# A change to a kernel

A Trainium2 kernel in raw Bass. Each change is traced through the code before it is run; then its result is given, and at the end why.

## The inputs

From the reference program:

~~~python
kernel_name = 'mk_metaformer_d1_conv_nchw256_r2_3d605d'
~~~

The reference program's inputs, by name, type and shape:

~~~text
x: float32 [16, 128, 32, 32]
L0_conv_m1_Win: float32 [2048, 1024]
L0_conv_m1_convw: float32 [1024, 1, 4]
L0_conv_m1_convb: float32 [1024]
L0_conv_m1_Wx: float32 [68, 1024]
L0_conv_m1_Wdt: float32 [1024, 64]
L0_conv_m1_bdt: float32 [1024]
L0_conv_m1_Alog: float32 [1024, 2]
L0_conv_m1_D: float32 [1024]
L0_conv_m1_Wout: float32 [1024, 1024]
L0_conv_m2_Win: float32 [2048, 1024]
L0_conv_m2_convw: float32 [1024, 1, 4]
L0_conv_m2_convb: float32 [1024]
L0_conv_m2_Wx: float32 [68, 1024]
L0_conv_m2_Wdt: float32 [1024, 64]
L0_conv_m2_bdt: float32 [1024]
L0_conv_m2_Alog: float32 [1024, 2]
L0_conv_m2_D: float32 [1024]
L0_conv_m2_Wout: float32 [1024, 1024]
L0_conv_ln1_g: float32 [1024]
L0_conv_ln1_b: float32 [1024]
L0_conv_ln2_g: float32 [1024]
L0_conv_ln2_b: float32 [1024]
L0_conv_W_mid: float32 [128, 128]
L0_conv_W_spa: float32 [1024, 1024]
L0_conv_b_spa: float32 [1024]
L0_conv_W_res: float32 [128, 128]
L0_ffn_W_gat: float32 [128, 16]
L0_ffn_att_src: float32 [4, 4]
L0_ffn_att_dst: float32 [4, 4]
L0_ffn_b_gat: float32 [16]
L0_ffn_ln_gamma: float32 [16]
L0_ffn_ln_beta: float32 [16]
L0_ffn_W1: float32 [4, 128, 256]
L0_ffn_b1: float32 [4, 256]
L0_ffn_W2: float32 [4, 256, 128]
L0_ffn_b2: float32 [4, 128]
L0_ffn_edge_index: int32 [2, 524288]
~~~

## The kernel

This version passes the check below. Parts that the changes do not touch are left out, as marked.

~~~python
from contextlib import ExitStack
import concourse.bass as bass
from concourse import mybir
ALU = mybir.AluOpType
ACT = mybir.ActivationFunctionType
AX = mybir.AxisListType
F32 = mybir.dt.float32
BF16 = mybir.dt.bfloat16
I32 = mybir.dt.int32
P = 128
LOG_P = 7
B, C, S = 16, 128, 1024
# ... lines 13 to 19 left out
M = B * S
LOG_M = 14
NE = 524288
BINS = M // P
# ... lines 24 to 29 left out
KF = 1 << LOG_F
# ... lines 31 to 38 left out
FR = 64
# ... lines 40 to 46 left out
    def __init__(self, eng, sem, base=0):
        self.eng, self.sem, self.base, self.n = eng, sem, base, 0
# ... lines 49 to 64 left out
    plan = []
    for k in range(1, LOG_E + 1):
        if k >= LOG_F:
            plan.append((FLIP, LOG_F - 1, k - LOG_F))
        if k > LOG_F:
            plan.append((TURN, LOG_F - 1, 0))
            plan += [(UP, LOG_F - 1, b) for b in range(k - LOG_F - 1, -1, -1)]
            plan += [(UP, LOG_F - 1 if b < LOG_F - 1 else b - 1, b) for b in range(LOG_F - 1, LOG_P - 1, -1)]
            plan.append((TURN, LOG_F - 1, 0))
        for b in range((LOG_P if k > LOG_F else k) - 1, -1, -1):
            plan.append((BOTH, k, b) if k < LOG_F else (UP, LOG_F - 1 if b < LOG_F - 1 else b - 1, b))
    return plan
def sides(keys, s, b, half):
    r = 1 << b
    if s > b:
        at = keys.rearrange("p (n s m b r) -> p n s m b r", s=2, m=1 << (s - b - 1), b=2, r=r)
        return [at[:, :, half, :, x, :] for x in range(2)]
    at = keys.rearrange("p (b s r) -> p b s r", b=2, s=2)
    return [at[:, x, half, :] for x in range(2)]
NI = 2 * NQ
NJ = KC * NI
SCAN_AT = 9
OUT_AT = 18
UNITS = 6
STEPS = KC * (NI - 1) + OUT_AT + (4 * KC - 1) // UNITS + 3
PRE_TICKS = 5
TICKS = 3
PACKETS = 7
# ... lines 93 to 98 stand in the diff
CH = QW // P
def image_end(n):
    return KC * (n // 4) + OUT_AT + (KC * (n % 4) + KC - 1) // UNITS
def sort_places(plan):
    stages, groups = {}, {}
    tick, turn, last = 0, 0, None
    def place(n):
        return (n // PRE_TICKS - B, n % PRE_TICKS) if n < B * PRE_TICKS else divmod(n - B * PRE_TICKS, TICKS)
    for n, (kind, _, _) in enumerate(plan):
        if kind == TURN:
            t, q = last
            first = PACKETS * (t + 1) + TURN_LAG[min(q, TICKS - 1)]
            for g in range(KF // QW):
                groups[divmod(first + g, PACKETS)] = (turn, g)
            turn += 1
            tick = B * PRE_TICKS + TICKS * (t + 2) + (1 if q >= TICKS - 1 else 0)
        elif kind == FLIP:
            stages.setdefault(last, []).append(n)
        else:
            last = place(tick)
            stages.setdefault(last, []).append(n)
            tick += 1
    return stages, groups
def unit_chunks(t, y):
    s, d = divmod(t - OUT_AT, KC)
    at = UNITS * d + UNITS // 3 * y
    return [4 * KC * s + u for u in range(at, at + UNITS // 3) if u < 4 * KC and 0 <= s < NI]
def program(nc, a, stop=99):
# ... lines 127 to 129 left out
    def sem(name):
        return ctx.enter_context(nc.semaphore(name))
# ... lines 132 to 134 left out
    with ctx:
        stage = ctx.enter_context(ExitStack())
        def sb(name, shape, dt, where=None):
            return (where or ctx).enter_context(nc.sbuf_tensor(name, shape, dt))
        def ps(name, shape, dt, where=None):
            return (where or ctx).enter_context(nc.psum_tensor(name, shape, dt))
        sorted_d, first_d, len_d, sums_d, r_d, sz_d, xt_d, v_d, tab_d = (
            scr[k] for k in ("sorted", "first", "len", "sums", "r", "sz", "xt", "v", "tab"))
# ... lines 143 to 150 left out
        row_pos = sb("row_pos", [P, 1], F32)
        b_pos = sb("b_pos", [P, 1], F32)
        bin_key = sb("bin_key", [P, 4], I32)
        rounds_i = sb("rounds_i", [1, 1], I32)
# ... lines 155 to 167 left out
        with ExitStack() as st, nc.Block() as block:
            w = [{k: a[f"m{m}_{k}"] for k in ("WinT", "convw", "convb", "WxT", "WdtT", "bdt", "Alog", "D", "WoutT")}
                 for m in (1, 2)]
            keys = [sb(f"keys{n}", [P, KF], F32, st) for n in range(2)]
# ... lines 172 to 199 left out
            part_i = sb("part_i", [P, 1], I32, st)
            gray_i = sb("gray_i", [P, 1], I32, st)
            bit_i = sb("bit_i", [P, 8], I32, st)
# ... lines 203 to 205 left out
            row_i = sb("row_i", [P, 3], I32, st)
# ... lines 207 to 209 left out
            slots_i = sb("slots_i", [1, 1], I32, st)
# ... lines 211 to 223 left out
            raw = [act[:, 2].rearrange("p k n -> p (k n)").bitcast(I32),
                   xT[:, 1].rearrange("p k n -> p (k n)").bitcast(I32)]
# ... lines 226 to 228 left out
            s_stored, s_first, s_rowi, s_len, s_lend = (
                first_sem(n) for n in ("s_stored", "s_first", "s_rowi", "s_len", "s_lend"))
# ... lines 231 to 297 left out
            spare = keys[1 - keys_in(len(plan))]
# ... lines 299 to 303 left out
            pad = w_in[0:1, 0, 4, :].bitcast(I32)
            @block.sync
            def _(sp):
# ... lines 307 to 382 left out
                for t in range(STEPS):
# ... lines 384 to 406 left out
                        for x in range(2):
                            sp.wait_ge(s_xos[x], 16 * 2 * (s - NQ + 1))
                        load_xt(s)
                    if t == KC * NQ + 1:
                        sp.wait_ge(s_dtm, dt_use(KC * (NQ - 1), -1) + 1)
                        load_x(1)
                    n = outs_at.get(t - 1)
                    if n is not None and n < B:
                        sp.wait_ge(s_xo, n + 1)
                        sp.dma_start(xt_d[NQ + n // 4].rearrange("p k (i c) -> p i k c", i=4)[:, n % 4],
                                     xo[n % 2].rearrange("p (k c) -> p k c", k=KC)).then_inc(s_xos[n % 2], 16)
                        if n == B - 1:
                            sp.wait_ge(s_sn, B)
                            load_ln(1)
                    elif n is not None:
                        sp.wait_ge(s_v, n - B + 1)
                        sp.dma_start(v_d[n - B], xo[n % 2]).then_inc(s_vst[n % 2], 16)
                    n = rests_at.get(t)
                    if n is not None:
                        i = n - B
                        if i >= 2:
                            sp.wait_ge(s_vst[n % 2], 16 * (i // 2))
                        else:
                            sp.wait_ge(s_xos[n % 2], 16 * B // 2)
                        sp.dma_start(xo[n % 2], r_d[i]).then_inc(s_rx[n % 2], 16)
                    load_in(2 * t + 4)
                    for c in unit_chunks(t, 2):
# ... lines 434 to 441 stand in the diff
                                     last[:].bitcast(I32)).then_inc(s_stored, 16)
                        with nc.allow_non_contiguous_dma(reason="one key of a row"):
                            sp.dma_start(first_d[:, :], last[:, 0:1]).then_inc(s_first, 16)
                        sp.wait_ge(s_first, 16)
                        sp.wait_ge(s_mz, NJ)
                        sp.dma_start(firsts, first_d[:, :].rearrange("p o -> o p").partition_broadcast(P)
                                     .rearrange("p o n -> p (o n)")).then_inc(s_first, 16)
                    if t == search + 3:
                        sp.wait_ge(s_len, 1)
                        with nc.allow_non_contiguous_dma(reason="three places of a row"):
                            sp.dma_start(len_d[:, :].rearrange("o p -> p o"), ends_f[:]).then_inc(s_lend, 16)
                        sp.wait_ge(s_lend, 16)
                        sp.dma_start(len_row, len_d[:, :].rearrange("(x o) p -> x o p", x=1)).then_inc(s_lend, 16)
                for x in range(2):
                    sp.wait_ge(s_vst[x], 16 * B // 2)
                sp.wait_ge(s_lend, 32)
            @block.gpsimd
            def _(g):
                g.memset(ident[:], 0.0).then_inc(s_const, 1)
                g.memset(eps5[:], 1e-5)
                g.memset(eps6[:], 1e-6)
                for x in range(2):
                    g.memset(padded[x][:], 0.0)
                g.iota(part_i[:], pattern=[[0, 1]], base=0, channel_multiplier=1)
                g.wait_ge(s_const, 1)
                g.affine_select(out=ident[:], in_=ident[:], compare_op=ALU.not_equal, fill=1.0, base=0,
                                pattern=[[-1, P]], channel_multiplier=1).then_inc(s_const, 1)
# ... lines 469 to 475 stand in the diff
                                         bass.IndirectOffsetOnAxis(ap=row_i[:, x:x + 1], axis=0)).then_inc(s_rows, 16)
                g.wait_ge(s_rows, 48)
            @block.tensor
            def _(t_):
                def turn(place):
                    if place in groups:
                        n, g = groups[place]
                        old = keys[keys_in(turns[n])]
                        t_.wait_ge(s_cmp, half_done(turns[n], g // (GB // 2)))
                        t_.wait_ge(s_tev, n * GB + g)
                        for k in range(QW // P):
                            last = t_.transpose(turn_ps[:, k * P:(k + 1) * P],
                                                old[:, g * QW + k * P:g * QW + (k + 1) * P], ident[:])
                        last.then_inc(s_turn, 1)
                def transposed(b):
                    if b < B:
                        t_.wait_ge(s_px[b % 2], 16 * (b // 2 + 1))
                        t_.wait_ge(s_xs, b)
                        for k in range(KC):
                            last = t_.transpose(out_ps[:, k // 4, (k % 4) * P:(k % 4 + 1) * P],
                                                xin[b % 2][:, k * P:(k + 1) * P], ident[:])
                        last.then_inc(s_pt, 1)
                def in_part(j, z, half):
                    n = 2 * j + z
                    s = j // KC
                    if not half:
                        t_.wait_ge(s_win[n % WIN], 16 * (n // WIN + 1))
# ... lines 503 to 522 left out
                def spread(s, b):
                    t_.wait_ge(s_dte, dt_use(KC * s, b))
                    t_.matmul(dt_ps[:], ident[0:XD, DTR + b:DTR + b + 1].to_broadcast([XD, P]), dbl[:],
# ... lines 526 to 549 left out
                for b in range(B):
                    t_.wait_ge(s_xs, b + 1)
                    t_.wait_ge(s_pa, b)
                    for h in range(HALF):
# ... lines 554 to 556 left out
                        last = t_.matmul(out_ps[:, 2 + h], ident[0:1, 0:1].to_broadcast([1, P]), b_spa[:, h * QW:(h + 1) * QW],
# ... lines 558 to 609 left out
            def _(s_):
                def turned(place):
                    if place in groups:
                        n, g = groups[place]
                        new = keys[1 - keys_in(turns[n])]
# ... lines 615 to 756 left out
            def _(v):
# ... lines 758 to 781 left out
                def sort_stage(n):
                    kind, s, b = plan[n]
                    x = keys_in(n)
                    for half in range(2):
# ... lines 786 to 791 left out
                        if kind != FLIP:
                            compare(keys[x][:], keys[1 - x][:], s, b, half, kind == BOTH and half == 1)
                        else:
                            part = keys[x][:, half * KF // 2:(half + 1) * KF // 2]
                            v.tensor_scalar(part, part, sign[:, b:b + 1], None, ALU.mult).then_inc(s_cmp, 1)
# ... lines 797 to 893 left out
                first = keys[0][:]
                high = keys[1][:].bitcast(I32)
                v.wait_ge(s_edges, 32)
                ck(v.tensor_scalar(first, src_i, 0.0, float(M), ALU.is_lt, ALU.mult))
                v.tensor_scalar(high, dst_i, LOG_M, None, ALU.logical_shift_right)
                ck(v.tensor_tensor(first, src_i, first, ALU.add))
                v.tensor_scalar(dst_i, dst_i, M - 1, None, ALU.bitwise_and)
                ck(v.tensor_scalar(high, high, 1.0, None, ALU.min))
                ck(v.scalar_tensor_tensor(out=dst_i, in0=high, scalar=float(M), in1=dst_i, op0=ALU.mult, op1=ALU.max))
                v.scalar_tensor_tensor(out=high, in0=first, scalar=float(M - 1), in1=high, op0=ALU.is_ge, op1=ALU.max)
                ck(v.tensor_scalar(src_i, first, float(M - 1), 0.0, ALU.min, ALU.max))
                ck(v.tensor_scalar(first.bitcast(I32), dst_i, KEY_DST, KEY_BIAS | KEY_EDGE, ALU.logical_shift_left,
                                   ALU.bitwise_or))
                ck(v.tensor_tensor(first.bitcast(I32), first.bitcast(I32), src_i, ALU.bitwise_or))
                ck(v.tensor_scalar(dst_i, dst_i, KEY_LAST, LAST_KEY, ALU.logical_shift_left, ALU.bitwise_or))
                v.copy_predicated(first, high, dst_i.bitcast(F32)).then_inc(s_keys, 1)
# ... lines 910 to 918 left out
                for t in range(STEPS):
# ... lines 920 to 938 left out
                    if t == search + 2:
# ... lines 940 to 946 left out
                        ck(v.scalar_tensor_tensor(out=ends_f[:], in0=row_f[:], scalar=float(KF), in1=n_in[:],
                                                  op0=ALU.mult, op1=ALU.add))
                        v.sem_inc(s_len, 1)
                        v.tensor_copy(row_pos[:], ends_f[:, 0:1])
                        ck(v.tensor_copy(b_pos[:], ends_f[:, 1:2]))
                    if t == search + 5:
# ... lines 953 to 956 left out
                        ck(v.tensor_scalar(len_f[:, 1], len_f[:, 1], float(-P), None, ALU.add))
                        ck(v.tensor_reduce(len_max[:], len_f.rearrange("x o p -> x (o p)"), AX.X, ALU.max))
                        ck(v.tensor_scalar(slots_i[:], len_max[:], float(P + 1 + 2 * FR - 1), None, ALU.add))
                        ck(v.tensor_scalar(slots_i[:], slots_i[:], LOG_2FR, None, ALU.logical_shift_right))
                        ck(v.tensor_copy(len_max[:], slots_i[:]))
                        ck(v.tensor_scalar(rounds_i[:], len_max[:], float(PAIRS + 1), float(PAIRS), ALU.max,
# ... lines 963 to 966 left out
        n_last = sb("n_last", [P, BINS], F32)
        dst_n = sb("dst_n", [P, BINS, HEADS], F32)
# ... lines 969 to 1102 left out
                    op = v.tensor_tensor(w_att[:, n].rearrange("p h e -> p (h e)"), w_row[:, 0:H16], att[:, n, :], ALU.mult)
                ck(op)
                v.tensor_reduce(w_row[:, H16:ROW].rearrange("p (n h) -> p n h", n=2), w_att[:], AX.X,
                                ALU.add).then_inc(s_wt, 1)
                statistics(0)
                for b in range(B):
                    statistics(b + 1)
                    table(b - 1)
                table(B - 1)
            @block.scalar
            def _(s):
                def normalise(b):
                    if b < B:
                        s.wait_ge(s_st, b + 1)
                        s.wait_ge(s_sh, b)
                        s.activation(std8[:], mean8[:, b % 2, :, 1], ACT.Sqrt, bias=eps5[:, 0:1]).then_inc(s_std, 1)
                        s.wait_ge(s_sh, b + 1)
                        if b >= 2:
                            s.wait_ge(s_bk, b - 1)
                        for k in range(KC):
                            last = s.activation(normed[:, b % 2, k, :], tok_ps[:, b % 2, k, :], ACT.Identity,
                                                bias=bias8[:, b % 2, k:k + 1], scale=scale8[:, b % 2, k:k + 1])
                        last.then_inc(s_norm, 1)
                normalise(0)
                for b in range(B):
                    s.wait_ge(s_bk, b + 1)
                    s.activation(tok_t[:, b, :], chan_ps[:].rearrange("p k n -> p (k n)"), ACT.Copy).then_inc(s_tk, 1)
                    normalise(b + 1)
# ... lines 1131 to 1136 stand in the diff
        s_fall = sem("s_fall")
        s_fell = sem("s_fell")
        s_w = sem("s_w")
        s_packed = sem("s_packed")
        s_block = sem("s_block")
        s_app = sem("s_app")
        s_reset = sem("s_reset")
        s_free = sem("s_free")
        s_turned = sem("s_turned")
        s_copied = sem("s_copied")
        s_under = sem("s_under")
        s_mw = sem("s_mw")
        s_hid = sem("s_hid")
        s_gelu = sem("s_gelu")
        s_yp = sem("s_yp")
        s_yc = sem("s_yc")
        s_yst = [sem(f"s_yst{n}") for n in range(SLOTS)]
        with ExitStack() as st, nc.Block() as block:
            F1 = FR + 1
            edge_k = sb("edge_k", [P, FR], I32, st)
            merge_k = [sb(f"merge_k{n}", [P, FR], F32, st) for n in range(2)]
            back = sb("back", [P, FR], F32, st)
            lo_cap = sb("lo_cap", [P, 1], F32, st)
            sum_at = sb("sum_at", [P, 1], F32, st)
            sum_cap = sb("sum_cap", [P, 1], F32, st)
            bin_f = sb("bin_f", [P, 1], F32, st)
            node_i = sb("node_i", [P, FR], I32, st)
            loop_k = sb("loop_k", [P, FR], I32, st)
            edge_i = sb("edge_i", [P, FR], I32, st)
            n_edge = sb("n_edge", [P, 1], F32, st)
            next_lo = sb("next_lo", [P, 1], F32, st)
            key_at = sb("key_at", [P, 1], I32, st)
# ... lines 1169 to 1177 stand in the diff
            is_loop = sb("is_loop", [P, FR], F32, st)
            got = sb("got", [P, 2, FR, ROW], F32, st)
            by_value = sb("by_value", [P, ROW, FR], F32, st)
            hold0 = sb("hold0", [P, HEADS, F1], F32, st)
            hold1 = sb("hold1", [P, HEADS, F1], F32, st)
            a_dst = sb("a_dst", [P, HEADS, F1], F32, st)
            sink = sb("sink", [P, HEADS, F1], F32, st)
            logit = sb("logit", [P, HEADS, F1], F32, st)
            peak = sb("peak", [P, HEADS, F1], F32, st)
            fall = sb("fall", [P, HEADS, FR], F32, st)
            under = sb("under", [P, HEADS, FR], F32, st)
            keep_ps = ps("keep_ps", [P, 3 * QW], F32, st)
            keep = keep_ps[:, 0:SUMS * F1].rearrange("p (h e f) -> p h e f", h=HEADS, e=EXP + 1)
            add = sb("add", [P, HEADS, EXP + 1, F1], F32, st)
            run = sb("run", [P, OUTS, F1], F32, st)
            dist_f = sb("dist_f", [P, FR], F32, st)
            dist = sb("dist", [P, FR], I32, st)
            moved = sb("moved", [P, FR], I32, st)
            hop_ps = ps("hop_ps", [P, QW], I32, st)
            hop = hop_ps[:, 0:LOG_FR * FR].rearrange("p (b f) -> p b f", f=FR)
            b_mark = hop_ps[:, LOG_FR * FR:QW]
            one_f = sb("one_f", [P, FR], F32, st)
            sums = sb("sums", [P, 2, FR, OUTS], F32, st)
            w1 = sb("w1", [P, EXP, D2], F32, st)
            w2 = sb("w2", [P, EXP, FH, P], F32, st)
            b1 = sb("b1", [P, EXP, FH], F32, st)
            b2 = sb("b2", [1, EXP, P], F32, st)
# ... lines 1205 to 1211 left out
            def rounds(eng):
                return eng.value_load(rounds_i[0:1, 0:1], min_val=1, max_val=((NE + P + 2 * FR) >> LOG_2FR) - PAIRS)
# ... lines 1214 to 1231 left out
            def _(t):
# ... lines 1233 to 1243 left out
                for n in range(NQ_ALL * EXP):
# ... lines 1245 to 1248 left out
                    t.matmul(y_ps[:, n % 2], ident[0:1, 0:1].to_broadcast([1, P]),
                             b2[:, e, :].unsqueeze(1).to_broadcast([1, QW // P, P]), start=True, stop=False)
                    t.wait_ge(s_gelu, n + 1)
                    for c in range(QW // P):
                        for f in range(FH):
                            last = t.matmul(y_ps[:, n % 2, c * P:(c + 1) * P], hid[:, n % 2, f, c * P:(c + 1) * P],
                                            w2[:, e, f, :], start=False,
                                            stop=(c == QW // P - 1 and f == FH - 1))
                    last.then_inc(s_yp, 1)
            @block.gpsimd
            def _(g):
                g.iota(back[:], pattern=[[-1, FR]], base=FR - 1, channel_multiplier=0,
                       allow_small_or_imprecise_dtypes=True)
                g.iota(bin_f[:], pattern=[[0, 1]], base=0, channel_multiplier=P,
                       allow_small_or_imprecise_dtypes=True)
                g.iota(lo_cap[:], pattern=[[0, 1]], base=P, channel_multiplier=P,
                       allow_small_or_imprecise_dtypes=True)
                g.iota(sum_cap[:], pattern=[[0, 1]], base=TR - FR, channel_multiplier=TR,
                       allow_small_or_imprecise_dtypes=True)
                g.iota(b_node[:], pattern=[[1, BINS]], base=0, channel_multiplier=BINS)
                g.memset(n_last[:], 0.0)
                g.memset(hold0[:], 0.0)
                g.memset(a_dst[:], 0.0)
                g.memset(sink[:], -BIG)
                g.memset(peak[:], 0.0)
                g.memset(one_f[:], 1.0)
                g.memset(run[:], 0.0)
                g.memset(sums[:, 1], 0.0).then_inc(s_block, 1)
                g.memset(sums[:, 0], 0.0).then_inc(s_gc, 1)
                g.sem_inc(s_free, 1)
# ... lines 1279 to 1287 stand in the diff
                                             bass.IndirectOffsetOnAxis(ap=src_at[:, y, t:t + 1], axis=0))\
                            .then_inc(s_got[y], 16)
                def append(y):
                    g.indirect_dma_start(sums_d[:, :], bass.IndirectOffsetOnAxis(ap=out_at[:, y, 0:1], axis=0),
# ... lines 1292 to 1320 stand in the diff
                                       ALU.bitwise_or))
                    ck(v.tensor_tensor(loop_k[:], loop_k[:], node_i[:], ALU.bitwise_or))
                    ck(v.scalar_tensor_tensor(out=merge_k[0][:], in0=edge_k[:].bitcast(F32),
                                              scalar=bin_key[:, 3:4].bitcast(F32), in1=loop_k[:].bitcast(F32),
                                              op0=ALU.min, op1=ALU.min))
                    for n, b in enumerate(range(LOG_FR - 1, -1, -1)):
                        old, new = (merge_k[(n + x) % 2][:].rearrange("p (m b r) -> p m b r", b=2, r=1 << b)
                                    for x in range(2))
                        v.tensor_tensor(new[:, :, 0], old[:, :, 0], old[:, :, 1], ALU.min)
                        ck(v.tensor_tensor(new[:, :, 1], old[:, :, 0], old[:, :, 1], ALU.max))
                    merged = merge_k[LOG_FR % 2][:].bitcast(I32)
                    v.tensor_scalar(src_at[:, y], merged, M - 1, None, ALU.bitwise_and)
                    ck(v.tensor_scalar(edge_i[:], merged, LOG_M, 1, ALU.logical_shift_right, ALU.bitwise_and))
                    ck(v.tensor_copy(is_edge[:, y], edge_i[:]))
                    ck(v.tensor_reduce(n_edge[:], is_edge[:, y], AX.X, ALU.add))
# ... lines 1336 to 1347 stand in the diff
                        ck(v.tensor_reduce(n_same[:, n:n + part], same[:], AX.X, ALU.add))
                    ck(v.tensor_tensor(n_last[:], n_last[:], n_same[:], ALU.add))
                def spread(x, n):
                    return x.unsqueeze(1).to_broadcast([P, n, FR])
                def compute(ck, y):
                    row = by_value[:]
                    v.tensor_scalar(is_loop[:], is_edge[:, y], -1.0, 1.0, ALU.mult, ALU.add)
                    v.tensor_copy(hold0[:, :, 1:F1], spread(is_edge[:, y], HEADS))
                    v.tensor_copy(logit[:, :, 0:1], peak[:, :, FR:F1])
                    v.tensor_copy(add_r[:, :, 0:1], run[:, 0:SUMS, FR:F1])
                    v.tensor_copy(hold1[:, :, 0:1], a_dst[:, :, FR:F1])
                    ck(v.tensor_tensor_scan(dist_f[:], one_f[:], is_edge[:, y], 0.0, ALU.mult, ALU.add))
                    v.tensor_scalar(sink[:, :, 1:F1], spread(is_loop[:], HEADS), -BIG, None, ALU.mult)
                    ck(v.tensor_tensor(dist[:], dist_f[:], is_loop[:], ALU.mult))
                    for b in range(LOG_FR):
                        d = 1 << b
                        ck(v.tensor_scalar(hop[:, b], dist[:], b, 1, ALU.logical_shift_right, ALU.bitwise_and))
                        if b + 1 < LOG_FR:
                            ck(v.tensor_tensor(moved[:], dist[:], hop[:, b], ALU.mult), wait_apart)
                            ck(v.tensor_tensor(dist[:], dist[:], moved[:], ALU.subtract), wait_apart)
                            ck(v.tensor_tensor(dist[:, 0:FR - d], dist[:, 0:FR - d], moved[:, d:FR], ALU.add))
                    v.wait_ge(s_turned, 1)
                    v.sem_clear(s_turned)
                    ck(v.tensor_tensor(hold1[:, :, 1:F1], row[:, H16 + HEADS:ROW], spread(is_loop[:], HEADS), ALU.mult))
                    ck(v.tensor_tensor_scan(flat(a_dst), flat(hold0), flat(hold1), 0.0, ALU.mult, ALU.add))
                    ck(v.tensor_tensor(logit[:, :, 1:F1], row[:, H16:H16 + HEADS], a_dst[:, :, 1:F1], ALU.add))
                    ck(v.scalar_tensor_tensor(out=logit[:, :, 1:F1], in0=logit[:, :, 1:F1], scalar=0.2,
                                              in1=logit[:, :, 1:F1], op0=ALU.mult, op1=ALU.max))
                    ck(v.tensor_tensor_scan(flat(peak), flat(sink), flat(logit), 0.0, ALU.add, ALU.max))
                    v.tensor_tensor(under[:], logit[:, :, 1:F1], peak[:, :, 1:F1], ALU.subtract).then_inc(s_under, 1)
                    ck(v.tensor_tensor(fall[:], peak[:, :, 0:FR], peak[:, :, 1:F1], ALU.subtract))
                    v.scalar_tensor_tensor(out=fall[:], in0=fall[:], scalar=0.0, in1=sink[:, :, 1:F1], op0=ALU.min,
                                           op1=ALU.add).then_inc(s_fall, 1)
                    v.wait_ge(s_w, 1)
                    v.sem_clear(s_w)
                    ck(v.tensor_tensor(add[:, :, 0:EXP, 1:F1], row[:, 0:H16].rearrange("p (h e) f -> p h e f", e=EXP),
                                    add[:, :, EXP:EXP + 1, 1:F1].to_broadcast([P, HEADS, EXP, FR]), ALU.mult))
                    v.wait_ge(s_fell, 1)
                    v.sem_clear(s_fell)
                    v.wait_ge(s_free, 1)
                    v.sem_clear(s_free)
                    v.tensor_copy(run[:, SUMS:OUTS, 0:FR], peak[:, :, 0:FR])
                    ck(v.tensor_tensor_scan(run[:, 0:SUMS].rearrange("p x f -> p (x f)"), keep_r.rearrange("p x f -> p (x f)"),
                                            add_r.rearrange("p x f -> p (x f)"), 0.0, ALU.mult, ALU.add),
                       wait_apart)
                    for b in range(LOG_FR):
                        d = 1 << b
                        ck(v.copy_predicated(run[:, :, 0:FR - d], hop[:, b, d:FR].unsqueeze(1)
                                             .to_broadcast([P, OUTS, FR - d]), run[:, :, d:FR]), wait_apart)
                    ck(v.tensor_scalar(out_at[:, y], lo_at[:, y], bin_f[:, 0:1], sum_cap[:, 0:1], ALU.add, ALU.min))
                    v.sem_inc(s_packed, 1)
                v.memset(keep_ps[:], 0.0)
                v.wait_ge(s_gc, 1)
                ck = Chain(v, s_mch)
                v.tensor_scalar(b_mark, b_node[:], KEY_LAST, LAST_KEY, ALU.logical_shift_left, ALU.bitwise_or)
                v.tensor_copy(next_lo[:], bin_f[:])
                v.tensor_copy(out_at[:, 1], sum_cap[:])
# ... lines 1405 to 1424 stand in the diff
                    if 0 <= n < NQ_ALL * EXP:
                        g, e = divmod(n, EXP)
                        if g >= SLOTS and not e:
                            s.wait_ge(s_yst[g % SLOTS], 16 * (g // SLOTS))
                        s.wait_ge(s_yp, n + 1)
                        s.activation(ys[:, g % SLOTS, e], y_ps[:, n % 2], ACT.Copy).then_inc(s_yc, 1)
                def expert(n):
                    e = n % EXP
                    s.wait_ge(s_hid, n + 1)
                    if n >= 2:
                        s.wait_ge(s_yp, n - 1)
                    for f in range(FH):
                        op = s.activation(hid[:, n % 2, f], hid_ps[:, f], ACT.Gelu, bias=b1[:, e, f:f + 1])
                    op.then_inc(s_gelu, 1)
                    outcome(n - 1)
                s.wait_ge(s_mw, 96)
                s.wait_ge(s_gc, 1)
                def pair(i, work=()):
                    for y in range(2):
                        mine = list(work[y]) if work else []
                        wait_apart(s, (s_got[y], 16 * FR * i + 16 * FR))
                        s.activation(by_value[:], got[:, y].rearrange("p f x -> p x f"), ACT.Copy).then_inc(s_turned, 1)
                        for n in mine[0:1]:
                            expert(n)
                        s.wait_ge(s_under, 1)
                        s.sem_clear(s_under)
                        s.activation(add[:, :, EXP, 1:F1], under[:], ACT.Exp).then_inc(s_w, 1)
                        s.wait_ge(s_fall, 1)
                        s.sem_clear(s_fall)
                        s.activation(keep[:, :, :, 1:F1], fall[:].unsqueeze(2).to_broadcast([P, HEADS, EXP + 1, FR]),
                                     ACT.Exp).then_inc(s_fell, 1)
                        for n in mine[1:3]:
                            expert(n)
                        s.wait_ge(s_packed, 1)
                        s.sem_clear(s_packed)
                        wait_apart(s, (s_app, 16 * (2 * i + y) + 16))
                        s.activation(sums[:, y], run[:, :, 0:FR].rearrange("p x f -> p f x"),
                                     ACT.Copy).then_inc(s_copied, 1)
                        s.wait_ge(s_copied, 1)
                        s.sem_clear(s_copied)
                        s.sem_inc(s_block, 1)
                        s.sem_inc(s_free, 1)
                        for n in mine[3:]:
                            expert(n)
                share = [NQ_ALL * EXP * r // (2 * PAIRS) for r in range(2 * PAIRS + 1)]
                for i in range(PAIRS):
                    pair(i, [range(share[r], share[r + 1]) for r in (2 * i, 2 * i + 1)])
                outcome(NQ_ALL * EXP - 1)
                with s.Fori(0, rounds(s)) as i:
                    pair(i + PAIRS)
# ... lines 1475 to 1488 left out
        with ExitStack() as st, nc.Block() as block:
# ... lines 1490 to 1496 left out
            g_tok = sb("g_tok", [P, EXP, BINS], F32, st)
            g_ps = ps("g_ps", [P, EXP, BINS], F32, st)
            out_ps = ps("comb_ps", [P, 2, QW], F32, st)
            out = a["out"].rearrange("b c h w -> b c (h w)")
            found = sb("found", [P, BINS, OUTS], F32, st)
            total = found[:, :, 0:SUMS].rearrange("p n (h e) -> p n h e", e=EXP + 1)
            top = found[:, :, SUMS:OUTS]
            many = sb("many", [P, BINS, HEADS], F32, st)
            at_last = sb("at_last", [P, BINS, HEADS], F32, st)
# ... lines 1506 to 1508 left out
            more = sb("more", [P, BINS, HEADS, EXP + 1], F32, st)
            agg2 = more[:].rearrange("p n h e -> p (n h e)")[:, 0:BINS * H16].rearrange("p (n x) -> p n x", x=H16)
            gates = sb("gates", [P, BINS, EXP], F32, st)
            by_expert = sb("by_expert", [P, EXP, BINS], F32, st)
            agg = sb("agg", [P, BINS, HEADS, EXP], F32, st)
            rec = sb("rec", [P, BINS, HEADS], F32, st)
            vec = [sb(f"vec{i}", [P, BINS], F32, st) for i in range(3)]
            rank = sb("rank", [P, BINS, EXP], F32, st)
            beats = sb("beats", [P, BINS], F32, st)
            score = sb("score", [P, BINS, EXP], F32, st)
            e_score = sb("e_score", [P, BINS, EXP], F32, st)
            params = sb("params", [P, 3, H16], F32, st)
            agg_f = agg[:].rearrange("p n h e -> p n (h e)")
            wide = [P, BINS, H16]
# ... lines 1523 to 1593 left out
            def _(v):
                ck = Chain(v, s_nch)
                def spread(x, n):
                    return x.unsqueeze(2).to_broadcast([P, BINS, n])
                def param(i):
                    return params[:, i, :].unsqueeze(1).to_broadcast(wide)
                nodes = [P, BINS, HEADS]
                v.memset(of_last[:], 1.0)
                v.tensor_scalar(many[:], n_last[:].unsqueeze(2).to_broadcast(nodes), 0.0, -BIG, ALU.is_equal, ALU.mult)
                ck(v.tensor_tensor(at_last[:], dst_n[:],
                                   row_last[:, H16:H16 + HEADS].unsqueeze(1).to_broadcast(nodes), ALU.add))
# ... lines 1605 to 1613 left out
                five = [P, BINS, HEADS, EXP + 1]
                ck(v.tensor_tensor(many[:], shrink[:, 1], n_last[:].unsqueeze(2).to_broadcast(nodes), ALU.mult))
                v.tensor_tensor(total, total, shrink[:, 0].unsqueeze(3).to_broadcast(five), ALU.mult)
                ck(v.tensor_tensor(more[:], of_last[:].unsqueeze(1).to_broadcast(five),
                                   many[:].unsqueeze(3).to_broadcast(five), ALU.mult))
# ... lines 1619 to 1646 left out
                            ck(v.tensor_tensor(rank[:, :, i], rank[:, :, i], beats[:], ALU.add))
                ck(v.tensor_scalar(gates[:], rank[:], 2.0, None, ALU.is_lt))
                ck(v.tensor_reduce(vec[0][:], score[:], AX.X, ALU.max))
                ck(v.tensor_tensor(rank[:], score[:], spread(vec[0][:], EXP), ALU.subtract))
                v.sem_inc(s_nv, 1)
                v.wait_ge(s_na, 2)
                ck(v.tensor_tensor(gates[:], gates[:], e_score[:], ALU.mult))
                ck(v.tensor_reduce(vec[0][:], gates[:], AX.X, ALU.add))
                ck(v.reciprocal(vec[1][:], vec[0][:]))
                v.tensor_tensor(by_expert[:].rearrange("p e n -> p n e"), gates[:], spread(vec[1][:], EXP),
                                ALU.mult).then_inc(s_nv, 1)
                v.wait_ge(s_gt, 2)
                for q in range(NQ_ALL + 1):
                    for c in range(CH):
                        n = CH * q + c
                        if q < NQ_ALL:
                            if n >= 4:
                                v.wait_ge(s_mix, n - 3)
                            j = CH * order[q] + c
                            v.tensor_tensor(diag[:, n % 4, 0:EXP // 2, :],
                                            ident[:].unsqueeze(1).to_broadcast([P, EXP // 2, P]),
                                            g_tok[:, 0:EXP // 2, j].unsqueeze(2).to_broadcast([P, EXP // 2, P]),
                                            ALU.mult).then_inc(s_dv, 1)
                        if c == 1 and q:
                            v.wait_ge(s_mix, CH * q)
                            v.wait_ge(s_xg[(q - 1) % 4], 16 * ((q - 1) // 4 + 1))
                            if q > 2:
# ... lines 1674 to 1680 stand in the diff
def layouts(inputs):
    import numpy as np
    def t(name):
        return np.ascontiguousarray(np.asarray(inputs[name]).T)
    c, f = "L0_conv_", "L0_ffn_"
    got = {"x": inputs["x"], "edges": inputs[f + "edge_index"]}
    for m in ("m1_", "m2_"):
        for k in ("Win", "Wx", "Wdt", "Wout"):
            got[m + k + "T"] = t(c + m + k)
        for k in ("convw", "convb", "bdt", "Alog", "D"):
            got[m + k] = inputs[c + m + k]
    for k in ("ln1_g", "ln1_b", "ln2_g", "ln2_b", "b_spa"):
        got[k] = inputs[c + k]
    for k in ("W_mid", "W_spa", "W_res"):
        got[k.lower() + "T"] = t(c + k)
    for k in ("W_gat", "att_src", "att_dst", "b_gat", "ln_gamma", "ln_beta", "W1", "b1", "W2", "b2"):
        got[k] = inputs[f + k]
    return {k: np.ascontiguousarray(v) for k, v in got.items()}
def kernel(**inputs):
    from concourse import bacc
    from concourse.bass_utils import run_bass_kernel_spmd
    nc = bacc.Bacc("TRN2", target_bir_lowering=False, num_devices=1)
    arrays, aps = {}, {}
    for name, array in layouts(inputs).items():
        arrays["in_" + name] = array
        aps[name] = nc.dram_tensor("in_" + name, array.shape, mybir.dt.from_np(array.dtype), kind="ExternalInput").ap()
    aps["scratch"] = {name: nc.dram_tensor("scratch_" + name, shape, dt, kind="Internal").ap()
                      for name, shape, dt in SCRATCH}
# ... lines 1709 to 1711 left out
~~~

## The check

Each version is built for the chip and then run in the instruction-level simulator with its race detector on. The run must end, and the outputs must be finite and agree with the reference within bounds. A version can fail by a data race, a semaphore race, a deadlock, NaN or inf, wrong values, a read of memory that it has not written, or a refusal by the build. The simulator fills memory that was never written with NaN and refuses most reads of bytes that still belong to an earlier tile. The race detector takes semaphore waits and drains, with what follows from them, as order. Queue order serves between TensorE's matmuls and transposes, except in the row-tile case below; on another engine it does not order a compute instruction's write after an earlier compute instruction's read, whatever the distance. It also counts as data races, when nothing orders them, two engines on one PSUM bank and 32-partition quadrant, reads included; two matmuls from different row tiles of one tiling mode into one bank and quadrant; and two Pool instructions in which different Q7 cores both read or both write the same 16 partitions, the cores being counted from each operand's start partition. A wait on an engine's compute instruction covers its earlier compute instructions. Most reads of SBUF or PSUM bytes last written under another tensor's name are refused, padding included.

## Change 1, to the kernel above

~~~diff
--- before.py
+++ after.py
@@ -93,6 +93,8 @@
 TURN_LAG = (0, 2, 4)
 WIN, WOUT = 3, 4
 PAIRS = 9
+FIRST_LAST = (2 * PAIRS + 1) * FR
+PADS = -(-FIRST_LAST // P)
 NQ_ALL = B * S // QW
 SLOTS = 7
 AHEAD = 8
@@ -434,8 +436,9 @@
                         load_out(c + WOUT)
                     if t == search - 1:
                         sp.wait_ge(s_const, 3)
-                        sp.dma_start(sorted_d[NE:NE + P, :].rearrange("(o c) x -> o (c x)", o=1),
-                                     pad).then_inc(s_stored, 16)
+                        for n in range(PADS):
+                            sp.dma_start(sorted_d[NE + n * P:NE + (n + 1) * P, :].rearrange("(o c) x -> o (c x)", o=1),
+                                         pad).then_inc(s_stored, 16)
                         sp.wait_ge(s_cmp, done_at[-1])
                         last = keys[keys_in(len(plan))]
                         sp.dma_start(sorted_d[0:NE, :].rearrange("(p c) o -> p (c o)", p=P),
@@ -469,7 +472,7 @@
                 g.wait_ge(s_mz, NJ)
                 g.memset(pad, NO_KEY).then_inc(s_const, 1)
                 g.wait_ge(s_rowi, 1)
-                g.wait_ge(s_stored, 32)
+                g.wait_ge(s_stored, 16 * PADS + 16)
                 for x in range(3):
                     g.indirect_dma_start(row_of[x].bitcast(I32), None,
                                          sorted_d[0:NE, :].rearrange("(r c) o -> r (c o)", c=KF),
@@ -1131,6 +1134,7 @@
         stage.close()
         s_gc = sem("s_gc")
         s_key = sem("s_key")
+        s_last = sem("s_last")
         s_idx = sem("s_idx")
         s_got = [sem("s_got0"), sem("s_got1")]
         s_mch = sem("s_mch")
@@ -1169,9 +1173,10 @@
             lo_at = sb("lo_at", [P, 2, 1], F32, st)
             out_at = sb("out_at", [P, 2, 1], I32, st)
             b_at = sb("b_at", [P, 1], I32, st)
+            b_first = sb("b_first", [P, FIRST_LAST], I32, st)
             b_k = sb("b_k", [P, 2, FR], I32, st)
             b_node = sb("b_node", [P, BINS], I32, st)
-            same = sb("same", [P, BINS // 4, FR], F32, st)
+            same = sb("same", [P, BINS // 8, FR], F32, st)
             n_same = sb("n_same", [P, BINS], F32, st)
             src_at = sb("src_at", [P, 2, FR], I32, st)
             is_edge = sb("is_edge", [P, 2, FR], F32, st)
@@ -1279,9 +1284,12 @@
                 def load_keys():
                     g.indirect_dma_start(edge_k[:], None, sorted_d[:, :],
                                          bass.IndirectOffsetOnAxis(ap=key_at[:, 0:1], axis=0)).then_inc(s_key, 16)
+                def load_first_last():
+                    g.indirect_dma_start(b_first[:], None, sorted_d[:, :],
+                                         bass.IndirectOffsetOnAxis(ap=b_at[:, 0:1], axis=0)).then_inc(s_last, 16)
                 def load_last(y):
                     g.indirect_dma_start(b_k[:, y], None, sorted_d[:, :],
-                                         bass.IndirectOffsetOnAxis(ap=b_at[:, 0:1], axis=0)).then_inc(s_key, 16)
+                                         bass.IndirectOffsetOnAxis(ap=b_at[:, 0:1], axis=0)).then_inc(s_last, 16)
                 def gather(y):
                     for t in range(FR):
                         g.indirect_dma_start(got[:, y, t, :], None, tab_d[:, :],
@@ -1292,29 +1300,30 @@
                                          sums[:, y].rearrange("p f x -> p (f x)"), None).then_inc(s_app, 16)
                 g.wait_ge(s_reset, 1)
                 load_keys()
-                load_last(0)
-                def pair():
+                load_first_last()
+                def pair(first):
                     for y in range(2):
                         g.wait_ge(s_idx, 1)
                         g.sem_clear(s_idx)
                         load_keys()
-                        load_last(1 - y)
+                        if not first:
+                            load_last(1 - y)
                         gather(y)
                         g.wait_ge(s_block, 1)
                         g.sem_clear(s_block)
                         append(1 - y)
                 for _ in range(PAIRS):
-                    pair()
+                    pair(True)
                 n = rounds(g)
                 with g.Fori(0, n):
-                    pair()
+                    pair(False)
                 g.wait_ge(s_block, 1)
                 append(1)
                 wait_apart(g, (s_app, 32 * n + 32 * PAIRS + 16))
             @block.vector
             def _(v):
-                def merge(ck, r, y):
-                    v.wait_ge(s_key, 32 * r + 32)
+                def merge(ck, r, y, last_on):
+                    v.wait_ge(s_key, 16 * r + 16)
                     v.tensor_copy(lo_at[:, y], next_lo[:])
                     ck(v.tensor_scalar(node_i[:], back[:], next_lo[:, 0:1], lo_cap[:, 0:1], ALU.add, ALU.min))
                     ck(v.tensor_scalar(loop_k[:], node_i[:], KEY_DST, KEY_BIAS, ALU.logical_shift_left,
@@ -1336,12 +1345,13 @@
                     v.tensor_scalar(next_lo[:], next_lo[:], n_edge[:, 0:1], float(FR), ALU.subtract, ALU.add)
                     ck(v.tensor_tensor(row_pos[:], row_pos[:], n_edge[:], ALU.add))
                     v.tensor_copy(key_at[:], row_pos[:])
-                    ck(v.tensor_scalar(b_pos[:], b_pos[:], float(FR), float(NE), ALU.add, ALU.min))
-                    ck(v.tensor_copy(b_at[:], b_pos[:]))
+                    if last_on:
+                        ck(v.tensor_scalar(b_pos[:], b_pos[:], float(last_on), float(NE), ALU.add, ALU.min))
+                        ck(v.tensor_copy(b_at[:], b_pos[:]))
                     v.sem_inc(s_idx, 1)
-                def count(ck, y):
-                    part = BINS // 4
-                    key = b_k[:, y].bitcast(F32).unsqueeze(1).to_broadcast([P, part, FR])
+                def count(ck, keys):
+                    part = BINS // 8
+                    key = keys.bitcast(F32).unsqueeze(1).to_broadcast([P, part, FR])
                     for n in range(0, BINS, part):
                         mark = b_mark[:, n:n + part].bitcast(F32).unsqueeze(2).to_broadcast([P, part, FR])
                         ck(v.tensor_tensor(same[:], key, mark, ALU.is_equal))
@@ -1405,20 +1415,26 @@
                 v.tensor_copy(b_at[:], b_pos[:])
                 v.tensor_copy(key_at[:], row_pos[:]).then_inc(s_reset, 1)
                 v.wait_ge(s_reset, 1)
-                merge(ck, 0, 0)
-                count(ck, 0)
+                merge(ck, 0, 0, 0)
+                v.wait_ge(s_last, 16)
+                count(ck, b_first[:, 0:FR])
                 v.sem_clear(s_mch)
-                def pair(i):
+                def pair(r, first):
                     ck = Chain(v, s_mch)
                     for y in range(2):
-                        merge(ck, 2 * i + y + 1, 1 - y)
-                        count(ck, 1 - y)
+                        if first:
+                            merge(ck, r + y + 1, 1 - y, FIRST_LAST if r + y + 1 == 2 * PAIRS else 0)
+                            count(ck, b_first[:, (r + y + 1) * FR:(r + y + 2) * FR])
+                        else:
+                            merge(ck, r + y + 1, 1 - y, FR)
+                            v.wait_ge(s_last, 16 * (r + y + 1) - 16 * (2 * PAIRS - 1))
+                            count(ck, b_k[:, 1 - y])
                         compute(ck, y)
                     v.sem_clear(s_mch)
                 for i in range(PAIRS):
-                    pair(i)
+                    pair(2 * i, True)
                 with v.Fori(0, rounds(v)) as i:
-                    pair(i + PAIRS)
+                    pair(2 * i + 2 * PAIRS, False)
             @block.scalar
             def _(s):
                 def outcome(n):
@@ -1674,7 +1690,7 @@
                                 v.wait_ge(s_out[(q - 1) % 2], 16 * ((q - 1) // 2))
                             v.tensor_tensor(ost[:, (q - 1) % 2, :], out_ps[:, (q - 1) % 2, :], x2g[:, (q - 1) % 4, :],
                                             ALU.add).then_inc(s_fin, 1)
-SCRATCH = (("sorted", (NE + P, 1), I32), ("first", (P, 1), F32), ("len", (3, P), F32),
+SCRATCH = (("sorted", (NE + PADS * P, 1), I32), ("first", (P, 1), F32), ("len", (3, P), F32),
            ("sums", (P * TR, OUTS), F32), ("r", (B, C, S), F32), ("sz", (NJ, P, QW), F32), ("xt", (NI, P, KC, QW), F32),
            ("v", (B, C, S), F32), ("x2", (B, C, S), F32), ("y", (NQ_ALL, P, EXP * QW), F32),
            ("tab", (M, ROW), F32))
~~~

### Trace

1. Hunks in order.
 - Constants: FIRST_LAST = (2*9+1)*64 = 1216, PADS = ceil(1216/128) = 10.
 - Sync queue: ten pad stores into `sorted_d`, each +16 on `s_stored`.
 - Pool, first block: the wait becomes `16 * PADS + 16` = 176.
 - New semaphore `s_last`.
 - `b_first` [P, 1216] I32 is added; `same` shrinks from BINS//4 to BINS//8.
 - Pool, third block: `load_first_last`; `load_last` now increments `s_last`; `load_last` is issued only in the dynamic loop; `pair(first)`.
 - `merge(ck, r, y, last_on)`: waits `16 * r + 16` on `s_key`; the `b_pos`/`b_at` update is conditional.
 - `count(ck, keys)`: takes its keys as an operand and runs eight parts.
 - Vector driver: waits on `s_last`, slices of `b_first`, new round numbers.
 - SCRATCH: "sorted" grows to NE + 1280 rows.

2. Padding. The stores cover NE+0..NE+127, and so on up to NE+1152..NE+1279, which is exactly the new tensor. `pad` is written by `g.memset(pad, NO_KEY).then_inc(s_const, 1)`, and `sp.wait_ge(s_const, 3)` precedes the stores. `s_stored` totals 10*16 from the pads plus 16 from the key store, 176. The Pool wait asks for all 176, so no partial mix of in-flight DMAs can meet it. It also holds before the block ends, so `pad` is not released under a store. The destinations are disjoint.

3. Bounds of the wide load. `load_first_last` reads 1216 consecutive rows starting at `b_at`. With a start of at most NE, the last row is NE+1215, below NE+1280. The line that later advances `b_pos` clamps to `float(NE)`, and a 64-row load from there stays in range. The initial `b_pos` comes from `ends_f[:, 1:2]`, whose producing lines are left out.

4. Space. `b_first` adds 1216*4 = 4864 bytes per partition. `same` falls from 32*64*4 = 8192 to 16*64*4 = 4096. Net growth is 768 bytes; the total cannot be formed from the printed lines.

5. Round numbers for `s_key`. `load_keys` before the loop brings it to 16, and merge 0 waits 16. Pool trip k waits for the `s_idx` of merge k and then brings `s_key` to 16*(k+2); merge k+1 waits for that value. Trip 0: 32 against merge 1's 32. Trip 8: 160 against merge 9's 160. Trip 17: 304 against merge 18's 304. The counts agree and each load is released only after the previous one was waited for.

6. `b_first` slices. `v.wait_ge(s_last, 16)` precedes the first `count`, on columns 0:64. The static pairs use r = 0, 2, ..., 16, so counts 1..18 use columns 64:128 up to 1152:1216, the exact end. Merge 18 gets `last_on` = 1216 because 16+1+1 == 2*PAIRS. The `b_at` rewrite there follows the vector wait on `s_last` 16, so the wide load has finished reading `b_at`. This part closes. With BINS = 128, part = 16 gives eight full slices of `n_same`.

7. The tail of `merge` with `last_on` = 0. Is `key_at` finished when Pool is released? After the change the instructions in merge 0 are:
 `ck(v.tensor_tensor(row_pos[:], row_pos[:], n_edge[:], ALU.add))`
 `v.tensor_copy(key_at[:], row_pos[:])`
 `v.sem_inc(s_idx, 1)`
 The copy has no `ck` and no increment of its own. Before the change, `ck(v.tensor_scalar(b_pos...))` and `ck(v.tensor_copy(b_at...))` followed it; `ck` is the chained increment and wait, and a wait on a later Vector instruction covers the earlier copy. Both are now skipped in merges 0 to 17.

8. Does `v.sem_inc` itself order the copy? It is a separate operation behind the copy, not attached to it. The Trainium skill's PSUM page, under engine versus sequencer instructions, states that an increment on a sequencer instruction can fire once earlier work is dispatched, and that completion needs the increment on the producing instruction or a drain. No drain is printed here. The setup line `v.tensor_copy(key_at[:], row_pos[:]).then_inc(s_reset, 1)` shows the attached form; merge lacks it.

9. The consumer. Pool does `g.wait_ge(s_idx, 1)`, `g.sem_clear(s_idx)`, then `load_keys()`, an indirect DMA whose offsets are `key_at[:, 0:1]`. Its only link to Vector after merge 0 is `s_idx`. The last waited Vector instruction is the `row_pos` add, ahead of the copy. The write of `key_at` and the DMA's read of it are therefore unordered, on the very first Pool trip. The same holds for all eighteen merges with `last_on` = 0. Merge 18 and later have the `b_at` chain back and are covered for `key_at`.

10. Dynamic loop, `s_last` arithmetic. With i = 0, r = 18. Pool trip 18 (y = 0) runs `load_last(1)`, bringing `s_last` to 32 into `b_k[:, 1]`. Merge 19 is followed by a wait on 16*19 - 16*17 = 32 and `count(ck, b_k[:, 1])`. Next trip: 48 against 48, slot 0. Slots and values match.

11. Is `b_at` still being read when merge 19 rewrites it? Trip 18 issues `load_keys()` and then `load_last(1)`. Merge 19 opens with a wait on `s_key` 320, which covers only `load_keys`. It then writes `b_at` under `last_on` = FR, ahead of the `s_last` wait that comes after merge. The intervening `compute(ck, 1)` depends on trip 17's gathers, not on anything issued after `load_last` in trip 18. So the offset read of `load_last` and the Vector write of `b_at` are unordered. The old `32 * r + 32` covered both loads. `rounds` has min 1, so this loop is entered.

12. Could the `s_last` wait itself be met wrongly? Merge 19 increments `s_idx` before waiting for 32, so trip 19 may issue its `load_last` while trip 18's is still in flight. The Trainium skill's DMA page warns that increments of two in-flight DMAs on one semaphore can fill each other's count. That is a possible semaphore race, but later than steps 9 and 11.

13. `s_mch`. Each pair builds a fresh `Chain` and clears at its end; `count` ends in `ck(v.tensor_tensor(n_last...))` before the first clear. The body of `Chain` is mostly left out, but nothing in the change unbalances it.

14. Ranking. The padding, bounds and round counts hold. The earliest fault is the bare copy into `key_at` followed by a detached `sem_inc`, met in merge 0 against Pool's `load_keys`. The `b_at` overwrite in the dynamic loop is a second data race, and the mixed `s_last` count a possible third fault. The forecast is a data race, reported on SBUF `key_at` first.

Verdict before the run: it fails with a data race (chance of passing: 4 in 100).

### Result

The version failed with a data race.

~~~text
RaceCondition: Single-core race (core 0)
READ(key_at) without proper synchronization with prior op WRITE(key_at) which is DVE instruction #2717, but this READ is only synchronized with DVE instructions through #2716.
Prior Instruction I-19303 : DVE TensorCopy wait:S[s_mch]>=14 out=[dt.int32@key_at_set:[[1, 128], [1, 1]]] in=[dt.float32@row_pos_set:[[1, 128], [1, 1]]] 
Current Instruction I-15187 :  PL DMACopy out=[dt.int32@edge_k_set:[[64, 128], [1, 64]]] in=[dt.int32@scratch_sorted_set:[[1, 525568], [1, 1]], dt.int32@key_at_set:[[1, 128], [1, 1]], R[Pool_last_index_15185]] queue=qPoolDynamic mode=Copy oob_is_err=True cce_op=AluOpType.bypass single_packet=False ant_dge_precooked=False  update:S[s_key]+=16
~~~

## Trying a fix

Steps 7 to 9 found it: DVE #2717 is the `key_at` copy, I-15187 is Pool's `load_keys`, and #2716 is the last Vector instruction covered. The copy needs its own `ck`. Steps 11 and 12 need the `s_last` wait ahead of `merge`, so that wait moves too.

~~~diff
--- before.py
+++ after.py
@@ -1345,5 +1345,5 @@
                     v.tensor_scalar(next_lo[:], next_lo[:], n_edge[:, 0:1], float(FR), ALU.subtract, ALU.add)
                     ck(v.tensor_tensor(row_pos[:], row_pos[:], n_edge[:], ALU.add))
-                    v.tensor_copy(key_at[:], row_pos[:])
+                    ck(v.tensor_copy(key_at[:], row_pos[:]))
                     if last_on:
                         ck(v.tensor_scalar(b_pos[:], b_pos[:], float(last_on), float(NE), ALU.add, ALU.min))
@@ -1427,6 +1427,6 @@
                             count(ck, b_first[:, (r + y + 1) * FR:(r + y + 2) * FR])
                         else:
+                            v.wait_ge(s_last, 16 * (r + y + 1) - 16 * (2 * PAIRS - 1))
                             merge(ck, r + y + 1, 1 - y, FR)
-                            v.wait_ge(s_last, 16 * (r + y + 1) - 16 * (2 * PAIRS - 1))
                             count(ck, b_k[:, 1 - y])
                         compute(ck, y)
~~~

The chained wait completes `key_at` before `s_idx` rises. Merge 19 now waits for `s_last` 32 before it rewrites `b_at` and releases trip 19, so neither the offset race nor a mixed count remains. Trip 18 issues that load after merge 18 and without merge 19, so the earlier wait cannot deadlock. The extra `s_mch` count is absorbed by the chain and its clears. A fault resting on left-out lines remains the main risk. Chance of passing: 88 in 100.

The patched version passed the check.

The run confirms that the data race on `key_at` is gone and that no other fault showed; it was not run on a chip. By the code the patch cures the `key_at` race of step 9, and the `b_at` overwrite and mixed `s_last` count of steps 11 and 12. Neither hunk was run alone, so the moved `s_last` wait is not proven needed by a run. It gives up an overlap: in the dynamic loop `merge` no longer starts while `load_last` is in flight, as before the change. All of the wide first load stays.

## Why change 1 failed

The deciding rule, that a detached increment behind an unwaited compute instruction, with no drain between, is no completion signal, is in the Trainium skill's PSUM page on engine and sequencer instructions. That page counts semaphore operations among the sequencer instructions, and the message agrees: it puts Pool's read after Vector instructions only through #2716, the `row_pos` add, although `v.sem_inc(s_idx, 1)` stands behind the copy. Before the change, the wait on the later `b_at` copy protected the `key_at` copy. On that rule a chip could load keys from stale offsets: harm, not run.

The trace in hindsight. Steps 7 to 9 decided it, and they hold. Recounted and correct: 1216 columns, 10 pads, 176 on `s_stored`, 304 at merge 18, 768 bytes of growth, 32 and 48 on `s_last`.

The first result settles the `key_at` doubt only. Step 11's `b_at` overwrite and step 12's mixed `s_last` count were never reported by a run. By the code both were real in the failing version: trip 19's increment was ordered neither after the wait for 32 nor after the increments which that wait counted. The patched version has neither, since its `s_last` wait precedes `merge`, and so precedes both the `b_at` write and the `s_idx` increment.

Step 3 is wrong that the lines producing `ends_f` are left out: the instruction that writes it is printed, and what is left out is how its inputs `row_f` and `n_in` are made. The bound on the first `b_pos` rests on those lines. Step 13 rested on the left-out body of `Chain`, and step 4 formed no total. The pass contradicts none of the three.

To carry over. When a change makes trailing chained instructions conditional, check which earlier unchained write they had covered before a detached increment. When it splits one semaphore into two, check that each buffer's rewrite still follows a wait on the load that reads it.
